# A change to a kernel

A Trainium2 kernel in raw Bass. Each change is traced through the code before it is run; then its result is given, and at the end why.

## The inputs

From the reference program:

~~~python
kernel_name = 'mk_flamingo_gated_d2_seqx_r4_b286a4'
~~~

The reference program's inputs, by name, type and shape:

~~~text
x: float32 [4, 1024, 256]
ctx_1024: float32 [4, 77, 256]
mask_BxS_ff1: float32 [4, 1024]
mask_BxS2_ik0: int32 [4, 77]
g_xattn: float32 [2]
g_ffn: float32 [2]
L0_xattn_Ws: float32 [256, 256]
L0_xattn_W: float32 [256, 256]
L0_xattn_w: float32 [256, 1]
L0_xattn_b: float32 [1, 256]
L0_xattn_Wcw: float32 [1, 256]
L0_xattn_bcw: float32 [1]
L0_xattn_Wcb: float32 [1, 256]
L0_xattn_bcb: float32 [1]
L0_ffn_W: float32 [256, 256]
L0_ffn_b: float32 [256]
L0_ffn_lora_down: float32 [4, 100]
L0_ffn_lora_up: float32 [50, 4]
L0_ffn_down_aux: float32 [100, 256]
L0_ffn_up_aux: float32 [256, 50]
L1_xattn_Wq: float32 [256, 256]
L1_xattn_bq: float32 [256]
L1_xattn_Wk: float32 [256, 256]
L1_xattn_bk: float32 [256]
L1_xattn_Wv: float32 [256, 256]
L1_xattn_bv: float32 [256]
L1_xattn_Wo: float32 [256, 256]
L1_xattn_bo: float32 [256]
L1_ffn_router_w: float32 [16, 256]
L1_ffn_bias: float32 [16]
L1_ffn_gate_w: float32 [16, 256, 256]
L1_ffn_up_w: float32 [16, 256, 256]
L1_ffn_down_w: float32 [16, 256, 256]
L1_ffn_sh_gate_w: float32 [256, 512]
L1_ffn_sh_up_w: float32 [256, 512]
L1_ffn_sh_down_w: float32 [512, 256]
~~~

## The kernel

This version passes the check below. Parts that the changes do not touch are left out, as marked.

~~~python
from contextlib import ExitStack
import numpy as np
import concourse.bass as bass
from concourse import mybir
F32 = mybir.dt.float32
F16 = mybir.dt.float16
I32 = mybir.dt.int32
ALU = mybir.AluOpType
ACT = mybir.ActivationFunctionType
AX = mybir.AxisListType.X
P = 128
D = 256
KC = D // P
B, S, TXT = 4, 1024, 77
TOK = 512
NT = TOK // P
STEPS = B * S // TOK
# ... lines 18 to 20 left out
PAIRS = HC * TXT
# ... lines 22 to 24 left out
GRP = -(-TXT // 4)
# ... lines 26 to 28 left out
NEG = -1e30
SCALE = 2.5
EPS = 1e-5
# ... lines 32 to 44 stand in the diff
        self.const, self.r, self.half = const, r, const % HALVES
    def at(self, per, k):
        return self.const * per + k if self.r is None else self.r * (2 * per) + (self.const * per + k)
    def batch_at(self, per, k):
        return self.batch() * per + k if self.r is None else self.r * per + (self.const // 2 * per + k)
    def batch(self):
        return self.const // 2 if self.r is None else self.r + self.const // 2
    def index(self):
        return self.const if self.r is None else self.r * 2 + self.const
class Chain:
    def __init__(self, eng, sem):
        self.eng, self.sem, self.n, self.per, self.at = eng, sem, 0, None, None
    def begin(self, at):
        self.at, self.n = at, 0
    def end(self):
        assert self.per in (None, self.n)
        self.per = self.n
    def link(self, ins):
        ins.then_inc(self.sem, 1)
        self.n += 1
        self.eng.wait_ge(self.sem, self.at(self.per or 0, self.n))
def build(nc, a, out):
    ctx = ExitStack()
    with ctx:
        ctx.enter_context(nc.allow_non_contiguous_dma(reason="small vectors and matrices, once"))
        def sb(name, shape, dt=F32):
            return ctx.enter_context(nc.sbuf_tensor(name, shape, dt))
        def sem(name):
            return ctx.enter_context(nc.semaphore(name))
# ... lines 74 to 76 left out
        down = sb("down", [P, 3, 2, KC, D], F16)
        W0h, W0l, W1h, W1l, Wqh, Wql, Wkh, Wkl, Wvh, Wvl, Woh, Wol = (
            sb(n, [P, KC, D], F16) for n in ("W0h", "W0l", "W1h", "W1l", "Wqh", "Wql",
                                             "Wkh", "Wkl", "Wvh", "Wvl", "Woh", "Wol"))
# ... lines 81 to 86 left out
        text_bias = sb("text_bias", [P, KC, B * TXT])
        scan_norm = sb("scan_norm", [P, 2, 2, NT])
        text_now = sb("text_now", [P, KC, TXT])
# ... lines 90 to 93 left out
        ctxT_hi, ctxT_lo = sb("ctxT_hi", [P, KC, B * TXT], F16), sb("ctxT_lo", [P, KC, B * TXT], F16)
        gains = sb("gains", [P, 4])
        bcol = sb("bcol", [P, KC])
# ... lines 97 to 106 left out
        xT_hi, xT_lo = sb("xT_hi", [P, KC, TOK], F16), sb("xT_lo", [P, KC, TOK], F16)
        eT_hi, eT_lo = sb("eT_hi", [P, 2, KC, TOK], F16), sb("eT_lo", [P, 2, KC, TOK], F16)
# ... lines 109 to 113 left out
        qT_hi, qT_lo = sb("qT_hi", [P, KC, TOK], F16), sb("qT_lo", [P, KC, TOK], F16)
# ... lines 115 to 121 left out
        hid_hi, hid_lo = sb("hid_hi", [P, 4, TOK], F16), sb("hid_lo", [P, 4, TOK], F16)
# ... lines 123 to 128 left out
        ctxT = work[:, 0:KC * B * TXT].rearrange("p (k t) -> p k t", k=KC)
# ... lines 130 to 149 left out
        rank_a = work[:, 0:512].bitcast(F16).rearrange("p (t e f) -> p t e f", t=NT, e=E)
        rank_b = work[:, 1024:1536].bitcast(F16).rearrange("p (t e f) -> p t e f", t=NT, e=E)
        rs = work[:, 2048:2048 + 11 * NT * E].rearrange("p (r t e) -> p r t e", r=11, t=NT)
# ... lines 153 to 160 stand in the diff
        psU = ctx.enter_context(nc.psum_tensor("psU", [P, 2, 512], F32))
        psY = ctx.enter_context(nc.psum_tensor("psY", [P, 2, D], F32))
        RHO = 2
        consts = sem("consts")
        x_loaded = sem("x_loaded")
        xscan_loaded = sem("xscan_loaded")
        stored = [sem("stored0"), sem("stored1")]
# ... lines 168 to 174 stand in the diff
            sem(n) for n in ("setup_pe", "setup_dve", "setup_act", "setup_chain", "pool_chain"))
        ctx8_ready, kv_ps, kv_hi, kv_lo, kv_chain = (
            sem(n) for n in ("ctx8_ready", "kv_ps", "kv_hi", "kv_lo", "kv_chain"))
        xn_scan, xT_scan, hi_scan, lo_scan = (sem(n) for n in ("xn_scan", "xT_scan", "hi_scan", "lo_scan"))
        feat_ready = sem("feat_ready")
# ... lines 180 to 185 left out
        h_ready = sem("h_ready")
        rho_part = sem("rho_part")
        rhoT_ready, rho_ps = sem("rhoT_ready"), sem("rho_ps")
        sm_sub, sm_exp = sem("sm_sub"), sem("sm_exp")
# ... lines 190 to 198 left out
        logit_ps, score_ready = sem("logit_ps"), sem("score_ready")
# ... lines 200 to 209 left out
        def expert(e, what):
            if e < E:
                return w256(a[f"L1_ffn_{what}_w"][e])
            s = e - E
            if what == "down":
# ... lines 215 to 231 stand in the diff
            if e >= 0:
                return ex, e
            return (Step(ex.const - 1, ex.r), e + EX) if ex.const else None
# ... lines 235 to 241 left out
        def kv_stage(i, sc, st):
            if st is None:
                return (sc, i - KV0) if sc and sc.const == 0 else (None, 0)
            return (st, i - KV) if st.half == 0 and st.const else (None, 0)
# ... lines 246 to 254 left out
        def _(sp):
            def load_x(st):
                if st.const:
                    sp.wait_ge(xn_ready, st.at(3, -2))
                sp.dma_start(xin[:, :, :], xv[st.index()]).then_inc(x_loaded, 16)
            def load_scan(st):
                if st.const:
                    sp.wait_ge(xn_scan, st.at(1, 0))
                sp.dma_start(xscan[:, :, :], xv[st.index()]).then_inc(xscan_loaded, 16)
            load_scan(Step(0))
            sp.dma_start(ctx_rows[0:TXT], a["ctx_1024"].rearrange("b t d -> t b d")).then_inc(text_loaded, 16)
            sp.dma_start(Ws, w256(a["L0_xattn_Ws"])).then_inc(text_loaded, 16)
            sp.dma_start(wcol[:, :], a["L0_xattn_w"].rearrange("(k p) o -> p (k o)", p=P)).then_inc(text_loaded, 16)
            sp.dma_start(bcol[:, :], a["L0_xattn_b"].rearrange("o (k p) -> p (k o)", p=P)).then_inc(text_loaded, 16)
            smalls = ["L0_xattn_W", "L0_ffn_W", "L1_xattn_Wk", "L1_xattn_Wv", "L1_xattn_Wq", "L1_xattn_Wo"]
            for n, name in enumerate(smalls):
                dst = small_stage[n].rearrange("p (k d) -> p k d", k=KC)
                sp.dma_start(dst, w256(a[name])).then_inc(small_loaded[n], 16)
            for n, name in enumerate(("Wcw", "Wcb")):
                sp.dma_start(wc_cols[:, n, :], a[f"L0_xattn_{name}"].rearrange("o (k p) -> p (o k)", p=P)).then_inc(wc_loaded, 16)
            for n, name in enumerate(("bcw", "bcb")):
                sp.dma_start(bc_row[:, n:n + 1], a[f"L0_xattn_{name}"].partition_broadcast(P)).then_inc(wc_loaded, 16)
            sp.dma_start(mask_int, a["mask_BxS2_ik0"].partition_broadcast(P)).then_inc(wc_loaded, 16)
            sp.dma_start(up_rows, a["L0_ffn_up_aux"].rearrange("(c p) u -> p c u", p=P)).then_inc(lora_loaded, 16)
            sp.dma_start(lora_dT[0:100], a["L0_ffn_lora_down"].rearrange("r d -> d r")).then_inc(lora_loaded, 16)
            sp.dma_start(lora_uT[0:4], a["L0_ffn_lora_up"].rearrange("u r -> r u")).then_inc(lora_loaded, 16)
            sp.dma_start(down_aux[0:100], a["L0_ffn_down_aux"]).then_inc(lora_loaded, 16)
            sp.dma_start(rw_rows[0:E], a["L1_ffn_router_w"].rearrange("e (k p) -> e k p", k=KC)).then_inc(lora_loaded, 16)
            for n, name in enumerate(("g_xattn", "g_ffn")):
                sp.dma_start(gains[:, 2 * n:2 * n + 2], a[name].partition_broadcast(P)).then_inc(rows_loaded, 16)
            for dst, name in ((bq, "L1_xattn_bq"), (bk, "L1_xattn_bk")):
                sp.dma_start(dst[:, :], a[name].rearrange("(k p) -> p k", p=P)).then_inc(rows_loaded, 16)
            for dst, name in ((b1_row, "L0_ffn_b"), (bo_row, "L1_xattn_bo"), (bv_row, "L1_xattn_bv"), (rbias, "L1_ffn_bias")):
# ... lines 288 to 318 stand in the diff
                    before = Step(ex.const - 1, ex.r)
                    sp.wait_ge(y_used, before.at(HID, HID))
# ... lines 321 to 336 stand in the diff
                sp.wait_ge(stored[h], 16 * B)
        @block.gpsimd
        def _(pool):
# ... lines 340 to 345 left out
            pool.wait_ge(text_loaded, 64)
            for k in range(KC):
                last = pool.tensor_tensor(wslide[:, k, 31:32], wslide[:, k, 31:32], wcol[:, k:k + 1], ALU.add)
            last.then_inc(consts, 1)
            cn.link(pool.memset(head_mask[:, :, :], 1.0))
            cn.link(pool.affine_select(out=head_mask[:, :, :], in_=head_mask[:, :, :], compare_op=ALU.is_ge, fill=0.0,
                                       base=0, pattern=[[-DH, HC], [0, TXT]], channel_multiplier=1))
            pool.affine_select(out=head_mask[:, :, :], in_=head_mask[:, :, :], compare_op=ALU.is_ge, fill=0.0,
                               base=DH - 1, pattern=[[DH, HC], [0, TXT]], channel_multiplier=-1).then_inc(consts, 1)
            cn.link(pool.memset(pair_mask[:, :, :, :], 1.0))
            cn.link(pool.affine_select(out=pair_mask[:, :, :, :], in_=pair_mask[:, :, :, :], compare_op=ALU.is_ge, fill=0.0,
                                       base=0, pattern=[[P, PCH], [-TXT, HC], [0, DH]], channel_multiplier=1))
            pool.affine_select(out=pair_mask[:, :, :, :], in_=pair_mask[:, :, :, :], compare_op=ALU.is_ge, fill=0.0,
                               base=TXT - 1, pattern=[[-P, PCH], [TXT, HC], [0, DH]], channel_multiplier=-1).then_inc(consts, 1)
            cn.link(pool.memset(head_sel[:, :, :, :], 0.0))
            pool.affine_select(out=head_sel[:, :, :, :], in_=head_sel[:, :, :, :], compare_op=ALU.not_equal, fill=1.0,
                               base=0, pattern=[[-HC, KC], [-1, HC], [0, TXT]], channel_multiplier=1).then_inc(consts, 1)
# ... lines 363 to 368 left out
            pool.memset(peakT[:, :], 0.0).then_inc(consts, 1)
            def slot(i, sc, st, ex):
# ... lines 371 to 377 stand in the diff
                if kst and 0 <= k0 < KVN:
                    for n in range(2 * k0, min(2 * (k0 + 1), 9)):
                        pool.wait_ge(kv_hi, kst.batch_at(9, n + 1))
                        lo, hi, src = kv_parts(n)
                        pool.tensor_tensor(lo, src, hi, ALU.subtract).then_inc(kv_lo, 1)
                if st is None:
                    return
                for m in range(2 * PCH):
                    if i == SCORE_SLOTS[m]:
# ... lines 387 to 393 stand in the diff
                for n, (lh, ll, rh, rl) in enumerate(terms):
                    pe.matmul(out_, lh, rh, start=n == 0, stop=False)
# ... lines 396 to 401 left out
            pe.wait_ge(text_loaded, 64)
            for b in range(B):
                for k in range(KC):
                    last = turn(psG[:, k, b * TXT:(b + 1) * TXT], ctx_rows[0:TXT, b, k * P:(k + 1) * P], TXT)
            last.then_inc(setup_pe, 1)
            pe.wait_ge(setup_dve, 1)
# ... lines 408 to 411 left out
            last.then_inc(setup_pe, 1)
            def setup_rest():
                pe.wait_ge(wc_loaded, 80)
                for n in range(2):
                    for k in range(KC):
                        last = pe.matmul(psG[:, n, 0:B * TXT], wc_cols[:, n, k:k + 1].to_broadcast([P, P]), ctxT[:, k, :],
                                         start=k == 0, stop=k == KC - 1)
                last.then_inc(setup_pe, 1)
                pe.wait_ge(lora_loaded, 80)
                for c in range(2):
                    pe.transpose(psY[0:50, 0, c * P:(c + 1) * P], up_rows[:, c, :], ident[:, :])
                for k in range(KC):
                    turn(psY[:, 1, 128 + k * E:128 + (k + 1) * E], rw_rows[0:E, k, :], E)
                pe.matmul(psF[0:4, 2, 0:D], lora_dT[0:100, :], down_aux[0:100, :], start=True, stop=True).then_inc(setup_pe, 1)
                pe.wait_ge(setup_dve, 4)
                pe.matmul(psF[0:50, 2, 0:D], lora_uT[0:4, 0:50], lora1[0:4, :], start=True, stop=True).then_inc(setup_pe, 1)
                pe.wait_ge(setup_dve, 5)
                pe.wait_ge(small_loaded[1], 16)
                wnat = small_stage[1].rearrange("p (o d) -> p o d", o=2)
                for k in range(KC):
                    pe.matmul(psU[:, k, 0:D], lora2[0:50, k * P:(k + 1) * P], up_auxT[0:50, :], start=True, stop=False)
                    for o in range(2):
                        last = pe.matmul(psU[:, k, o * P:(o + 1) * P], wnat[:, o, k * P:(k + 1) * P], ident[:, :],
                                         start=False, stop=o == 1)
                last.then_inc(setup_pe, 1)
            def gate_up(ex, q):
# ... lines 438 to 440 left out
                if ex.const == 0 and f == 0:
                    pe.wait_ge(split_done, 3 * e + 2)
# ... lines 443 to 448 left out
            def down_half(ex, e, hf):
# ... lines 450 to 454 left out
                for t in (2 * hf, 2 * hf + 1):
                    last = product(psY[:, t % 2], [(hid_hi[:, (2 * e + f) % 4, t * P:(t + 1) * P],
                                                    hid_lo[:, (2 * e + f) % 4, t * P:(t + 1) * P],
                                                    down[:, e % 3, 0, f], down[:, e % 3, 1, f]) for f in range(2)])
# ... lines 459 to 464 left out
            def rho_set(st, g, c):
                js = range(min(4, TXT - 4 * g))
                pe.wait_ge(h_ready, st.at(2 * TXT, 8 * g + (c + 1) * len(js)))
                for j in js:
                    n = 8 * g + c * len(js) + j
# ... lines 470 to 482 stand in the diff
                    for c in range(KC):
# ... lines 484 to 489 stand in the diff
                            if st.const == 0:
                                pe.wait_ge(consts, 2)
                            else:
# ... lines 493 to 499 stand in the diff
                    due = halves_at(ex, i)
                    if due:
# ... lines 502 to 504 left out
                if sc:
                    scan(i, sc)
                kst, k0 = kv_stage(i, sc, st)
# ... lines 508 to 514 stand in the diff
                        if n >= 2:
                            pe.wait_ge(kv_hi, kst.batch_at(9, n - 1))
                        if n < 4:
# ... lines 518 to 526 left out
                                                                      Wvh[:, k, :], Wvl[:, k, :]) for k in range(KC)])
                        last.then_inc(kv_ps, 1)
                if st is None:
# ... lines 530 to 547 stand in the diff
                    pe.wait_ge(lo_ready, st.at(8, 2))
                    for t in range(NT):
                        last = product(psF[:, t // 2, t % 2 * D:t % 2 * D + D],
                                       [(xT_hi[:, k, t * P:(t + 1) * P], xT_lo[:, k, t * P:(t + 1) * P],
# ... lines 552 to 554 left out
                if i == LN3T:
                    pe.wait_ge(xn_ready, st.at(3, 2))
                    transpose_x(xT_ps)
                if i == QPROJ:
                    pe.wait_ge(lo_ready, st.at(8, 4))
                    for c in range(KC):
                        product(psF[:, c], [(Wqh[:, k, c * P:(c + 1) * P], Wql[:, k, c * P:(c + 1) * P],
                                             xT_hi[:, k], xT_lo[:, k]) for k in range(KC)]).then_inc(q_ps, 1)
# ... lines 563 to 613 left out
                if i == WO:
                    pe.wait_ge(lo_ready, st.at(8, 6))
                    for t in range(NT):
                        last = product(psF[:, t // 2, t % 2 * D:t % 2 * D + D],
                                       [(xT_hi[:, k, t * P:(t + 1) * P], xT_lo[:, k, t * P:(t + 1) * P],
# ... lines 619 to 621 left out
                if i == LN4T:
                    pe.wait_ge(xn_ready, st.at(3, 3))
                    transpose_x(xT_ps)
                if i == ROUTE:
                    pe.wait_ge(lo_ready, st.at(8, 8))
                    for t in range(NT):
                        last = product(psF[:, 0, t * E:(t + 1) * E],
# ... lines 629 to 635 stand in the diff
        def _(act):
            def high_half(dst, ready, per, n, st, done):
# ... lines 638 to 643 stand in the diff
                        g, c = s // 2, s % 2
                        if s == 0:
                            act.wait_ge(feat_ready, st.at(1, 1))
                            if st.const == 0:
                                act.wait_ge(rows_loaded, 128)
                                act.activation(gains[:, :], gains[:, :], ACT.Tanh).then_inc(setup_act, 1)
                        js = range(min(4, TXT - 4 * g))
                        if s >= 2:
                            act.wait_ge(rho_part, st.at(SETS, s - 1))
                        for j in js:
                            n = 8 * g + c * len(js) + j
                            act.activation(tanh_tiles[:, n % HRING], feat[:, c], ACT.Tanh,
                                           bias=text_now[:, c, 4 * g + j:4 * g + j + 1]).then_inc(h_ready, 1)
            def slot(i, sc, st, ex):
                if sc:
                    scan(i, sc)
                if ex:
                    if i % 3 > 0:
                        q = 2 * (i // 3) + i % 3 - 1
                        act.wait_ge(g_done, ex.at(HID, q + 1))
                        if q >= 4 or ex.const:
# ... lines 665 to 667 left out
                        act.copy(hid_hi[:, q % 4], tile3[:, q % 3]).then_inc(ghi_done, 1)
                    if i % 3 < 2:
                        q = 2 * (i // 3) + i % 3
                        act.wait_ge(gu_ps, ex.at(HID, q + 1))
                        if q >= 3 or ex.const:
                            act.wait_ge(glo_done, ex.at(HID, q - 2))
# ... lines 674 to 681 stand in the diff
                    act.wait_ge(sm_sub, st.at(1, 1))
                    act.activation(sm[:, 2], sm[:, 1], ACT.Exp).then_inc(sm_exp, 1)
                if i == FILM:
# ... lines 685 to 688 left out
                if i == LN2T:
                    high_half(xT_hi, xT_ps, 8, 0, st, hi_ready)
                if i == LN3T:
                    high_half(xT_hi, xT_ps, 8, 1, st, hi_ready)
                if i == QPROJ:
                    for c in range(KC):
                        act.wait_ge(q32_ready, st.at(2, c + 1))
                        act.copy(qT_hi[:, c], xn_t[:, c]).then_inc(q_hi, 1)
# ... lines 697 to 706 left out
                if i == OT:
                    high_half(xT_hi, xT_ps, 8, 2, st, hi_ready)
                if i == LN4T:
                    if st.const >= 2:
                        act.wait_ge(gu_ps, st.at(HID, -HID))
                    high_half(eT_hi[:, st.half], xT_ps, 8, 3, st, hi_ready)
                if i == ROUTE:
# ... lines 714 to 720 stand in the diff
            su.begin(lambda per, k: k)
            fr = Chain(dve, front_chain)
            sn = Chain(dve, scan_chain)
            kv = Chain(dve, kv_chain)
            def split(ch, hi, lo, src):
                ch.link(dve.tensor_copy(hi, src))
                return dve.tensor_tensor(lo, src, hi, ALU.subtract)
# ... lines 728 to 743 stand in the diff
                    d = dst.rearrange("p (j i) -> p i j", j=4)
                    op(d[:, 0:whole, :], src[:, 0:4 * whole].rearrange("p (i j) -> p i j", j=4))
                    su.link(op(d[:, whole, 0:TXT - 4 * whole], src[:, 4 * whole:TXT]))
                dve.wait_ge(setup_pe, 3)
                dve.wait_ge(wc_loaded, 80)
                for b in range(B):
                    for n, dst in enumerate((coef_w, coef_b)):
                        by_slot(dst[:, b], psG[:, n, b * TXT:(b + 1) * TXT], lambda d, s: dve.tensor_copy(d, s))
                    by_slot(text_mask[:, b], mask_int[:, b],
                            lambda d, s: dve.tensor_scalar(d, s, 1.0, -NEG, ALU.subtract, ALU.mult))
                dve.wait_ge(setup_pe, 4)
                dve.tensor_copy(up_auxT[0:50, :], psY[0:50, 0, :])
                split(su, RWh[:, :, :], RWl[:, :, :], psY[:, 1, 128:128 + KC * E].rearrange("p (k e) -> p k e", k=KC))
                dve.tensor_copy(lora1[0:4, :], psF[0:4, 2, 0:D]).then_inc(setup_dve, 1)
                dve.wait_ge(setup_pe, 5)
                dve.tensor_copy(lora2[0:50, :], psF[0:50, 2, 0:D]).then_inc(setup_dve, 1)
                for n, (hi, lo) in ((2, (Wkh, Wkl)), (3, (Wvh, Wvl)), (4, (Wqh, Wql)), (5, (Woh, Wol))):
                    dve.wait_ge(small_loaded[n], 16)
                    split(su, hi[:, :, :], lo[:, :, :], small_stage[n].rearrange("p (k d) -> p k d", k=KC))
                dve.wait_ge(setup_pe, 6)
                split(su, W1h[:, :, :], W1l[:, :, :], psU[:, :, 0:D]).then_inc(setup_dve, 1)
                dve.wait_ge(setup_act, 1)
                dve.wait_ge(rows_loaded, 128)
                dve.tensor_scalar(b1_row[:, :], b1_row[:, :], gains[:, 2:3], None, ALU.mult)
                dve.tensor_scalar(bo_row[:, :], bo_row[:, :], gains[:, 1:2], None, ALU.mult)
                dve.tensor_scalar(bq[:, :], bq[:, :], float(DH) ** -0.5, None, ALU.mult)
                su.link(dve.memset(combine[:, :, :, E:EX], 0.5))
                su.link(dve.tensor_scalar(combine[:, :, :, E:EX], combine[:, :, :, E:EX], gains[:, 3:4], None, ALU.mult))
                dve.wait_ge(consts, 9)
            def split_expert(n):
                e, what = staged[n]
                dve.wait_ge(stage_loaded[n % 3], 16 * (n // 3 + 1))
                if what == "down":
                    if e >= 4:
                        dve.wait_ge(down_stored[e % 4], 32 * (e // 4))
                    hi, lo, src = hid_hi[:, e % 4], hid_lo[:, e % 4], stage[n % 3]
                else:
                    hi, lo = (gate_hi, gate_lo) if what == "gate" else (up_hi, up_lo)
                    hi, lo, src = hi[:, e], lo[:, e], stage[n % 3].rearrange("p (k d) -> p k d", k=KC)
                split(su, hi, lo, src).then_inc(split_done, 1)
            def moments(ch, src, norm):
                mean = norm[:, 0]
                for t in range(NT):
                    last = dve.bn_stats(stats[:, t, :], src[:, t, :])
                ch.link(last)
                dve.tensor_tensor(mean, stats[:, :, 1], stats[:, :, 4], ALU.add)
                dve.tensor_tensor(dif[:, :], stats[:, :, 1], stats[:, :, 4], ALU.subtract)
                ch.link(dve.tensor_tensor(veps[:, :], stats[:, :, 2], stats[:, :, 5], ALU.add))
                dve.tensor_scalar(mean, mean, 0.5, None, ALU.mult)
                dve.tensor_tensor(dif[:, :], dif[:, :], dif[:, :], ALU.mult)
                ch.link(dve.tensor_scalar(veps[:, :], veps[:, :], 1.0 / D, EPS, ALU.mult, ALU.add))
                ch.link(dve.scalar_tensor_tensor(out=veps[:, :], in0=dif[:, :], scalar=0.25, in1=veps[:, :],
                                                 op0=ALU.mult, op1=ALU.add))
            def inverse_root(ch, rstd):
                ch.link(dve.tensor_scalar(rstd.bitcast(I32), veps[:, :].bitcast(I32), -0.5, 1597463007.0,
                                          ALU.mult, ALU.add))
# ... lines 800 to 811 left out
            def low_half(hi, lo, ready, per, n, st, done):
                for c in range(KC):
                    dve.wait_ge(ready, st.at(per, 2 * n + c + 1))
                    dve.tensor_tensor(lo[:, c], psF[:, c], hi[:, c], ALU.subtract).then_inc(done, 1)
# ... lines 816 to 825 left out
            def route(part, st):
                score, biased = rs[:, 1], rs[:, 2]
                by = biased.rearrange("p t (g n) -> p t g n", g=NG)
                if part == 0:
                    dve.wait_ge(score_ready, st.at(1, 1))
# ... lines 831 to 860 left out
            def choose(st, score):
# ... lines 862 to 864 left out
                fr.link(dve.tensor_reduce(total, rs[:, 9], AX, ALU.add))
                fr.link(dve.tensor_scalar(total, total, 1e-20, None, ALU.add))
# ... lines 867 to 870 left out
            def add_y(ex, e, hf):
# ... lines 872 to 874 left out
                for t in (2 * hf, 2 * hf + 1):
                    xt = x[:, ex.half, t]
# ... lines 877 to 904 stand in the diff
                    due = halves_at(ex, i)
                    if due:
                        add_y(*due)
                    if k < 2:
                        q = 2 * e + k
                        dve.wait_ge(tanh_done, ex.at(HID, q + 1))
                        dve.scalar_tensor_tensor(out=tile3[:, q % 3], in0=tile3[:, q % 3], scalar=1.0, in1=psG[:, k],
                                                 op0=ALU.add, op1=ALU.mult).then_inc(v_done, 1)
                        dve.wait_ge(v_done, ex.at(HID, q + 1))
                        dve.tensor_tensor(tile3[:, q % 3], tile3[:, q % 3], psU[:, k], ALU.mult).then_inc(g_done, 1)
# ... lines 915 to 918 left out
                if sc:
                    scan(i, sc)
                kst, k0 = kv_stage(i, sc, st)
# ... lines 922 to 929 left out
                if kst and 0 <= k0 < KVN:
                    for n in range(2 * k0, min(2 * (k0 + 1), 9)):
                        lo, hi, tmp = kv_parts(n)
                        dve.wait_ge(kv_ps, kst.batch_at(9, n + 1))
                        if n >= 2:
                            dve.wait_ge(kv_lo, kst.batch_at(9, n - 1))
# ... lines 936 to 946 left out
                        dve.tensor_copy(hi, tmp).then_inc(kv_hi, 1)
# ... lines 948 to 953 left out
                if i == SOFT:
# ... lines 955 to 959 left out
                    dve.tensor_tensor(sm[:, 1], sm[:, 0], smax[:, :].unsqueeze(2).to_broadcast([P, NT, SL]),
                                      ALU.subtract).then_inc(sm_sub, 1)
# ... lines 962 to 1004 left out
                if i == QPROJ:
                    for c in range(KC):
                        dve.wait_ge(q_ps, st.at(2, c + 1))
                        dve.tensor_scalar(xn_t[:, c], psF[:, c], float(DH) ** -0.5, bq[:, c:c + 1], ALU.mult,
                                          ALU.add).then_inc(q32_ready, 1)
                    for c in range(KC):
                        dve.wait_ge(q_hi, st.at(2, c + 1))
                        dve.tensor_tensor(qT_lo[:, c], xn_t[:, c], qT_hi[:, c], ALU.subtract).then_inc(q_lo, 1)
# ... lines 1013 to 1035 left out
                if i == OT:
                    low_half(xT_hi, xT_lo, hi_ready, 8, 2, st, lo_ready)
                if i == WO:
                    for j in range(2):
                        dve.wait_ge(wo_ps, st.at(2, j + 1))
                        xj = xs[:, 2 * j:2 * j + 2].rearrange("p t d -> p (t d)")
                        last = dve.scalar_tensor_tensor(out=xj, in0=psF[:, j], scalar=gains[:, 1:2], in1=xj,
                                                        op0=ALU.mult, op1=ALU.add)
                    fr.link(last)
                if i == LN4T:
                    low_half(eT_hi[:, st.half], eT_lo[:, st.half], hi_ready, 8, 3, st, lo_ready)
                if ROUTE <= i < SLOTS:
# ... lines 1048 to 1054 stand in the diff
          "L0_xattn_Ws", "L0_xattn_W", "L0_xattn_w", "L0_xattn_b", "L0_xattn_Wcw", "L0_xattn_bcw",
          "L0_xattn_Wcb", "L0_xattn_bcb", "L0_ffn_W", "L0_ffn_b", "L0_ffn_lora_down", "L0_ffn_lora_up",
          "L0_ffn_down_aux", "L0_ffn_up_aux", "L1_xattn_Wq", "L1_xattn_bq", "L1_xattn_Wk", "L1_xattn_bk",
# ... lines 1058 to 1073 left out
~~~

## The check

Each version is built for the chip and then run in the instruction-level simulator with its race detector on. The run must end, and the outputs must be finite and agree with the reference within bounds. A version can fail by a data race, a semaphore race, a deadlock, NaN or inf, wrong values, a read of memory that it has not written, or a refusal by the build. The simulator fills memory that was never written with NaN and refuses most reads of bytes that still belong to an earlier tile.

## Change 1, to the kernel above

~~~diff
--- before.py
+++ after.py
@@ -32,13 +32,15 @@
 HRING = 8
 SETS = 2 * GRP
 SLOTS = 3 * EX
-LN1, LN1T, FEAT = 0, 3, 5
+NORM1, NORM1T, FEAT = 0, 3, 5
+PRELUDE = SLOTS - 1 - FEAT
 SOFT, FILM, KV, KVN, X1, LN2, LN2T, LIN, LN3, LN3T, QPROJ, PEAK, PEAKT, SCORES, PV, OT, WO, LN4, LN4T, ROUTE = (
     1, 4, 7, 5, 8, 9, 12, 14, 15, 18, 20, 22, 30, (31, 36), (35, 41), 42, 44, 45, 48, 50)
 PEAK_SLOTS = [PEAK + u for u in range(NT * KC)]
 SCORE_SLOTS = [first + k // 2 for first in SCORES for k in range(PCH)]
-BUSY = (SCORES[0], SCORES[0] + 1, SCORES[1], SCORES[1] + 1, OT, LN4T)
-TANH_SLOTS = [i for i in range(7, 53) if i not in BUSY]
+BUSY = (LN2T, LN3T, QPROJ, SCORES[0], SCORES[0] + 1, SCORES[0] + 2, SCORES[1], SCORES[1] + 1, OT, LN4T,
+        PRELUDE + NORM1T)
+TANH_SLOTS = [i for i in range(1, SLOTS - 2) if i not in BUSY]
 KV0 = 20
 class Step:
     def __init__(self, const, r=None):
@@ -153,8 +155,10 @@
         xn_t = xn[:, :, :].rearrange("p a b -> p (a b)").rearrange("p (c t) -> p c t", c=2)
         xn_o = xn[:, :, :].rearrange("p t (c h d) -> p c t h d", c=KC, h=HC)
         stage = [tile3[:, n, :] for n in range(3)]
-        stage2 = down[:, :, :, :, :].rearrange("p r a b c -> p r (a b c)")
-        small_stage = stage + [stage2[:, n, :].bitcast(F32) for n in range(3)]
+        stage += [down[:, n].rearrange("p a b c -> p (a b c)").bitcast(F32) for n in range(3)]
+        small_stage = [t[:, h].rearrange("p k t -> p (k t)").bitcast(F32) for t in (eT_hi, eT_lo) for h in range(2)]
+        small_stage += [t[:, :, :].rearrange("p k t -> p (k t)").bitcast(F32) for t in (qT_hi, qT_lo)]
+        RING = len(stage)
         down_tmp = [(hid_hi, hid_lo, n) for n in range(4)]
         psF = ctx.enter_context(nc.psum_tensor("psF", [P, 3, 512], F32))
         psG = ctx.enter_context(nc.psum_tensor("psG", [P, 2, 512], F32))
@@ -168,7 +172,7 @@
         text_loaded, wc_loaded, lora_loaded, rows_loaded = (
             sem(n) for n in ("text_loaded", "wc_loaded", "lora_loaded", "rows_loaded"))
         small_loaded = [sem(f"small_loaded{n}") for n in range(6)]
-        stage_loaded = [sem(f"stage_loaded{n}") for n in range(3)]
+        stage_loaded = [sem(f"stage_loaded{n}") for n in range(RING)]
         split_done = sem("split_done")
         down_stored = [sem(f"down_stored{n}") for n in range(4)]
         setup_pe, setup_dve, setup_act, setup_chain, pool_chain = (
@@ -215,17 +219,22 @@
                 return w256(a["L1_ffn_sh_down_w"][s * D:(s + 1) * D, :])
             return w256(a[f"L1_ffn_sh_{what}_w"][:, s * D:(s + 1) * D])
         staged = [(e, what) for e in range(EX) for what in ("gate", "up", "down")]
-        def run(eng, slot):
+        def run(eng, prelude, slot):
             def side_by_side(sc, mi, ex):
                 for i in range(SLOTS):
                     slot(i, sc, mi, ex)
+                    if prelude and sc and i >= PRELUDE and not (sc.const == STEPS - 1 and sc.r is None):
+                        prelude(i - PRELUDE, Step(sc.const + 1, sc.r))
+            if prelude:
+                for j in range(FEAT + 1):
+                    prelude(j, Step(0))
             side_by_side(Step(0), None, None)
             side_by_side(Step(1), Step(0), None)
             side_by_side(Step(2), Step(1), Step(0))
-            side_by_side(Step(3), Step(2), Step(1))
             with eng.Fori(0, STEPS // 2 - 2) as r:
+                side_by_side(Step(3, r), Step(2, r), Step(1, r))
                 side_by_side(Step(4, r), Step(3, r), Step(2, r))
-                side_by_side(Step(5, r), Step(4, r), Step(3, r))
+            side_by_side(Step(STEPS - 1), Step(STEPS - 2), Step(STEPS - 3))
             side_by_side(None, Step(STEPS - 1), Step(STEPS - 2))
             side_by_side(None, None, Step(STEPS - 1))
         def earlier(ex, e):
@@ -288,31 +297,29 @@
                 sp.dma_start(dst[:, :], a[name].partition_broadcast(P)).then_inc(rows_loaded, 16)
             load_scan(Step(1))
             load_x(Step(0))
-            sp.wait_ge(setup_dve, 6)
-            for n in range(len(staged) + 3):
-                if n >= 3:
-                    sp.wait_ge(split_done, n - 2)
-                    e, what = staged[n - 3]
+            for n in range(len(staged) + RING):
+                if n >= RING:
+                    sp.wait_ge(split_done, n - RING + 1)
+                    e, what = staged[n - RING]
                     if what == "down":
                         src = down_tmp[e % 4]
                         sp.dma_start(down_dram[e, :, 0:TOK], src[0][:, e % 4, :]).then_inc(down_stored[e % 4], 16)
                         sp.dma_start(down_dram[e, :, TOK:2 * TOK], src[1][:, e % 4, :]).then_inc(down_stored[e % 4], 16)
                 if n < len(staged):
                     e, what = staged[n]
-                    sp.dma_start(stage[n % 3].rearrange("p (k d) -> p k d", k=KC), expert(e, what)).then_inc(stage_loaded[n % 3], 16)
+                    sp.dma_start(stage[n % RING].rearrange("p (k d) -> p k d", k=KC), expert(e, what)).then_inc(stage_loaded[n % RING], 16)
             for n in range(4):
                 sp.wait_ge(down_stored[n], 32 * len(range(n, EX, 4)))
             def load_down(st, e):
                 if e < 3:
-                    if st.const > 0 or st.r is not None:
+                    if st.const:
                         sp.wait_ge(y_ps, st.at(HID, 2 * (e - 3) + 2))
                 else:
                     sp.wait_ge(y_ps, st.at(HID, 2 * (e - 3) + 2))
                 sp.dma_start(down[:, e % 3].rearrange("p a b c -> p (a b c)"), down_dram[e]).then_inc(down_loaded[e % 3], 16)
-            def rest(ex, scan=True):
-                if scan:
-                    sc = Step(ex.const + 2, ex.r)
-                    load_scan(sc)
+            def rest(ex, load_next_scan=True, load_middle=True):
+                if load_next_scan:
+                    load_scan(Step(ex.const + 3, ex.r))
                 for e in range(3):
                     load_down(ex, e)
                 if ex.const:
@@ -321,16 +328,17 @@
                     sp.dma_start(ov[before.index()], x[:, before.half]).then_inc(stored[before.half], 16)
                 for e in range(3, EX):
                     load_down(ex, e)
-                    if e == 6 and scan:
-                        load_x(sc)
+                    if e == 6 and load_middle:
+                        load_x(Step(ex.const + 2, ex.r))
+            load_scan(Step(2))
             load_x(Step(1))
             rest(Step(0))
-            rest(Step(1))
             with sp.Fori(0, STEPS // 2 - 2) as r:
+                rest(Step(1, r))
                 rest(Step(2, r))
-                rest(Step(3, r))
-            rest(Step(STEPS - 2), scan=False)
-            rest(Step(STEPS - 1), scan=False)
+            rest(Step(STEPS - 3), load_next_scan=False)
+            rest(Step(STEPS - 2), load_next_scan=False, load_middle=False)
+            rest(Step(STEPS - 1), load_next_scan=False, load_middle=False)
             sp.wait_ge(y_used, STEPS * HID)
             sp.dma_start(ov[STEPS - 1], x[:, 1]).then_inc(stored[1], 16)
             for h in range(2):
@@ -371,7 +379,7 @@
                 if ex and i % 3 > 0:
                     q = 2 * (i // 3) + i % 3 - 1
                     pool.wait_ge(ghi_done, ex.at(HID, q + 1))
-                    if q >= 4 or ex.const or ex.r is not None:
+                    if q >= 4 or ex.const:
                         pool.wait_ge(y_ps, ex.at(HID, 2 * (q // 2) - 2))
                     pool.tensor_tensor(hid_lo[:, q % 4], tile3[:, q % 3], hid_hi[:, q % 4], ALU.subtract).then_inc(glo_done, 1)
                 kst, k0 = kv_stage(i, sc, st)
@@ -387,7 +395,7 @@
                         k, rows = m % PCH, ROWS[m % PCH]
                         pool.wait_ge(p_hi_ready, st.at(2 * PCH, m + 1))
                         pool.tensor_tensor(p_lo[0:rows, k], p32[0:rows, m % 2], p_hi[0:rows, k], ALU.subtract).then_inc(p_lo_ready, 1)
-            run(pool, slot)
+            run(pool, None, slot)
         @block.tensor
         def _(pe):
             def product(out_, terms):
@@ -470,13 +478,15 @@
                     last = pe.matmul(psF[32 * j:32 * j + 32, RHO, :], wslide[:, c, 31 - g:63 - g], tanh_tiles[:, n % HRING],
                                      start=g == 0 and c == 0, stop=c == 1 and 4 * (g + 1) + j >= TXT)
                 last.then_inc(rho_part, 1)
-            def scan(i, st):
-                if i == LN1T:
+            def prelude(j, st):
+                if j == NORM1T:
                     pe.wait_ge(xn_scan, st.at(1, 1))
-                    if st.const:
-                        pe.wait_ge(sm_sub, st.at(1, 0))
+                    if st.const == 1:
+                        pe.wait_ge(kv_hi, 9)
+                    if st.const >= 2:
+                        pe.wait_ge(score_ready, st.at(1, -1))
                     transpose_x(xT_scan)
-                if i == FEAT:
+                if j == FEAT:
                     if st.const == 0:
                         pe.wait_ge(setup_dve, 3)
                     pe.wait_ge(lo_scan, st.at(2, 2))
@@ -484,6 +494,7 @@
                         last = product(psF[:, c], [(W0h[:, k, c * P:(c + 1) * P], W0l[:, k, c * P:(c + 1) * P],
                                                     xT_hi[:, k], xT_lo[:, k]) for k in range(KC)])
                     last.then_inc(feat_ps, 1)
+            def scan(i, st):
                 for s in range(SETS):
                     if i == TANH_SLOTS[s] + 1:
                         if s == 0:
@@ -493,7 +504,7 @@
                                 pe.wait_ge(rhoT_ready, st.at(1, 0))
                         rho_set(st, s // 2, s % 2)
             def slot(i, sc, st, ex):
-                if sc and sc.const == 0 and i == FEAT + 1:
+                if sc and sc.const == 0 and i == 0:
                     setup_rest()
                 if ex:
                     k = i % 3
@@ -508,7 +519,10 @@
                 if kst and 0 <= k0 < KVN:
                     if k0 == 0:
                         pe.wait_ge(ctx8_ready, kst.batch_at(1, 1))
-                        pe.wait_ge(feat_ready, kst.at(1, 2) if kst.const else 1)
+                        if kst.const:
+                            pe.wait_ge(sm_sub, kst.at(1, 1))
+                        else:
+                            pe.wait_ge(feat_ready, 1)
                     flat_hi = ctx8_hi.rearrange("p k h t -> p k (h t)")
                     flat_lo = ctx8_lo.rearrange("p k h t -> p k (h t)")
                     for n in range(2 * k0, min(2 * (k0 + 1), 9)):
@@ -530,18 +544,18 @@
                     return
                 if i == SOFT:
                     pe.wait_ge(rhoT_ready, st.at(1, 1))
-                    if st.const:
+                    if st.const < STEPS - 1:
+                        pe.wait_ge(feat_ready, st.at(1, 2))
+                    else:
                         pe.wait_ge(score_ready, st.at(1, 0))
-                    else:
-                        pe.wait_ge(kv_hi, 9)
                     for t in range(NT):
                         last = turn(psF[:, 0, t * P:(t + 1) * P], rhoT[:, t * P:(t + 1) * P])
                     last.then_inc(rho_ps, 1)
                 if i == LN2T:
                     if st.half == 0 and st.const:
                         pe.wait_ge(kv_hi, st.batch_at(9, 9))
-                    elif st.const < STEPS - 1:
-                        pe.wait_ge(feat_ready, st.at(1, 2))
+                    else:
+                        pe.wait_ge(sm_sub, st.at(1, 1))
                     pe.wait_ge(xn_ready, st.at(3, 1))
                     transpose_x(xT_ps)
                 if i == LIN:
@@ -629,7 +643,7 @@
                                        [(eT_hi[:, st.half, k, t * P:(t + 1) * P], eT_lo[:, st.half, k, t * P:(t + 1) * P],
                                          RWh[:, k, :], RWl[:, k, :]) for k in range(KC)])
                     last.then_inc(logit_ps, 1)
-            run(pe, slot)
+            run(pe, prelude, slot)
             for e, hf in last_halves:
                 down_half(Step(STEPS - 1), e, hf)
         @block.scalar
@@ -638,6 +652,9 @@
                 for c in range(KC):
                     act.wait_ge(ready, st.at(per, 2 * n + c + 1))
                     act.copy(dst[:, c], psF[:, c]).then_inc(done, 1)
+            def prelude(j, st):
+                if j == NORM1T:
+                    high_half(xT_hi, xT_scan, 2, 0, st, hi_scan)
             def scan(i, st):
                 for s in range(SETS):
                     if i == TANH_SLOTS[s]:
@@ -674,8 +691,6 @@
                         else:
                             act.wait_ge(split_done, len(staged))
                         act.activation(tile3[:, q % 3], psG[:, q % 2], ACT.Tanh, scale=0.5).then_inc(tanh_done, 1)
-                if sc and i == LN1T:
-                    high_half(xT_hi, xT_scan, 2, 0, sc, hi_scan)
                 if st is None:
                     return
                 if i == SOFT + 1:
@@ -714,7 +729,7 @@
                     act.wait_ge(logit_ps, st.at(1, 1))
                     act.activation(rs[:, 0], psF[:, 0, 0:NT * E].rearrange("p (t e) -> p t e", t=NT), ACT.Tanh,
                                    scale=0.5).then_inc(score_ready, 1)
-            run(act, slot)
+            run(act, prelude, slot)
         @block.vector
         def _(dve):
             su = Chain(dve, setup_chain)
@@ -728,16 +743,17 @@
             su.link(dve.memset(coef_w[:, :, :], 0.0))
             su.link(dve.memset(coef_b[:, :, :], 0.0))
             su.link(dve.memset(text_mask[:, :, :], -3e38))
-            dve.wait_ge(setup_pe, 1)
-            su.link(dve.tensor_copy(ctxT, psG[:, :, 0:B * TXT]))
-            split(su, ctxT_hi[:, :, :], ctxT_lo[:, :, :], ctxT).then_inc(setup_dve, 1)
-            dve.wait_ge(setup_pe, 2)
-            dve.wait_ge(text_loaded, 64)
-            for c in range(KC):
-                last = dve.tensor_scalar(text_bias[:, c, :], psU[:, c, 0:B * TXT], bcol[:, c:c + 1], None, ALU.add)
-            last.then_inc(setup_dve, 1)
-            dve.wait_ge(small_loaded[0], 16)
-            split(su, W0h[:, :, :], W0l[:, :, :], small_stage[0].rearrange("p (k d) -> p k d", k=KC)).then_inc(setup_dve, 1)
+            def setup_text():
+                dve.wait_ge(setup_pe, 1)
+                su.link(dve.tensor_copy(ctxT, psG[:, :, 0:B * TXT]))
+                split(su, ctxT_hi[:, :, :], ctxT_lo[:, :, :], ctxT).then_inc(setup_dve, 1)
+                dve.wait_ge(setup_pe, 2)
+                dve.wait_ge(text_loaded, 64)
+                for c in range(KC):
+                    last = dve.tensor_scalar(text_bias[:, c, :], psU[:, c, 0:B * TXT], bcol[:, c:c + 1], None, ALU.add)
+                last.then_inc(setup_dve, 1)
+                dve.wait_ge(small_loaded[0], 16)
+                split(su, W0h[:, :, :], W0l[:, :, :], small_stage[0].rearrange("p (k d) -> p k d", k=KC)).then_inc(setup_dve, 1)
             def setup_rest():
                 def by_slot(dst, src, op):
                     whole = TXT // 4
@@ -877,28 +893,30 @@
                     last = dve.scalar_tensor_tensor(out=xt, in0=psY[:, t % 2], scalar=combine[:, ex.half, t, e:e + 1],
                                                     in1=xt, op0=ALU.mult, op1=ALU.add)
                 last.then_inc(y_used, 1)
-            def scan(i, st):
-                if i == 0:
+            def prelude(j, st):
+                if j == NORM1:
                     sn.begin(st.at)
-                if i == LN1:
-                    sn.link(dve.tensor_copy(text_now[:, :, :], text_bias[:, :, bass.ds(st.batch() * TXT, TXT)]))
                     dve.wait_ge(xscan_loaded, st.at(16, 16))
                     moments(sn, xscan, scan_norm[:, st.half])
-                if i == LN1 + 1:
+                if j == NORM1 + 1:
                     normalise(sn, xscan, scan_norm[:, st.half], xn_scan)
-                if i == LN1T:
+                    if st.const == 0:
+                        setup_text()
+                if j == NORM1T:
                     low_half(xT_hi, xT_lo, hi_scan, 2, 0, st, lo_scan)
-                if i == FEAT:
+                if j == FEAT:
+                    if st.const:
+                        dve.wait_ge(h_ready, st.at(2 * TXT, 0))
+                    dve.tensor_copy(text_now[:, :, :], text_bias[:, :, bass.ds(st.batch() * TXT, TXT)])
                     dve.wait_ge(feat_ps, st.at(1, 1))
                     dve.tensor_copy(feat[:, :, :], psF[:, 0:KC]).then_inc(feat_ready, 1)
-                if st.const == 0 and i == FEAT + 1:
-                    setup_rest()
-                if st.const == 0 and i > FEAT + 1:
-                    n0 = FEAT + 2
-                    for n in range(len(staged) * (i - n0) // (SLOTS - n0), len(staged) * (i + 1 - n0) // (SLOTS - n0)):
+                    sn.end()
+            def scan(i, st):
+                if st.const == 0:
+                    if i == 0:
+                        setup_rest()
+                    for n in range(len(staged) * i // (SLOTS - 3), min(len(staged) * (i + 1) // (SLOTS - 3), len(staged))):
                         split_expert(n)
-                if i == SLOTS - 1:
-                    sn.end()
             def slot(i, sc, st, ex):
                 if ex:
                     e, k = i // 3, i % 3
@@ -1048,7 +1066,7 @@
                     route(i - ROUTE, st)
                 if i == SLOTS - 1:
                     fr.end()
-            run(dve, slot)
+            run(dve, prelude, slot)
             for e, hf in last_halves:
                 add_y(Step(STEPS - 1), e, hf)
 INPUTS = ["x", "ctx_1024", "mask_BxS2_ik0", "g_xattn", "g_ffn",
~~~

### Trace

1. The hunks in order.
- Constants: `PRELUDE = SLOTS - 1 - FEAT`, a longer `BUSY`, and `TANH_SLOTS` over `range(1, SLOTS - 2)`.
- Staging: `stage` grows from 3 tiles (tile3) to 6 (tile3, then `down[:, 0..2]`). `small_stage` moves to eT_hi, eT_lo, qT_hi, qT_lo. `RING = len(stage)` = 6.
- `stage_loaded` becomes RING semaphores.
- `run` takes a `prelude`, and its loop bodies start one step earlier.
- SP: the wait on `setup_dve` 6 goes, the stage loop uses RING, and `rest` and the load order change.
- Pool: the `ex.r is not None` term goes, and `run(pool, None, slot)`.
- PE: norm transpose and FEAT move to `prelude`; setup_rest moves to slot 0; psF waits change (kv_hi, score_ready, sm_sub, feat_ready).
- ACT: high_half for the scan moves to `prelude`.
- DVE: `setup_text` becomes a function called inside the prelude; text_now is written at FEAT; setup_rest runs at slot 0; `split_expert` calls are spread over SLOTS - 3 slots.

2. Slot counts. The old TANH_SLOTS has 53 - 7 = 46 values less 6 busy, which is 40, equal to SETS = 2 * 20. ROUTE = 50 and the old last value 52 fit SLOTS = 54 (EX = 18). The new range 1..51 has 51 values. BUSY holds 12, 18, 20, 31, 32, 33, 36, 37, 42, 48 and 48 + 3 = 51, eleven in all, leaving 40. The last tanh is slot 50 and its rho_set is slot 51, issued before prelude(3). The counts close.

3. Pipeline steps. STEPS = 8, so Fori runs r = 0, 1. Scans run 0, 1, 2, then 3, 4 (r = 0), 5, 6 (r = 1), then 7. Experts run 0, then 1, 2, 3, 4, then 5, 6, 7. Preludes are 0 up front, then 1, 2, 3, then 4, 5, 6, 7; `sc.const == STEPS - 1 and sc.r is None` stops a ninth. Step(3, r).batch() is r + 1, as index 2r + 3 needs. Every expert step in the loop has const at least 1, so dropping `ex.r is not None` loses nothing.

4. First prelude. DVE waits xscan_loaded 16, runs moments and normalise, then setup_text, which waits setup_pe 1 and 2. PE issues both increments before `run`, needing text_loaded and setup_dve 1. Can PE block DVE here? setup_dve 1 follows setup_pe 1 inside setup_text, and SP issues the needed loads before its first wait, apart from loads that need nothing of these. NORM1T follows on PE, ACT and DVE through xT_scan, hi_scan and lo_scan. FEAT waits setup_dve 3, which W0's split gives. SP's load_scan(Step(1)) waits xn_scan 1, given in this prelude. It moves on.

5. text_now. `dve.tensor_copy(text_now...)` has no increment of its own; the copy of feat behind it increments feat_ready, and the Trainium skill's tensor page calls the Vector queue strict FIFO. The write waits `h_ready, st.at(2 * TXT, 0)`, all tanh reads of earlier steps. text_bias was written before the linked, waited copy in W0's split. No fault here.

6. setup_rest. PE waits setup_dve 4 and 5; DVE waits setup_pe 3, 4, 5, 6 and then setup_act 1. ACT gives setup_act in its scan s == 0, now slot 1, after feat_ready 1 and rows_loaded 128, neither depending on setup_rest. DVE then waits consts 9 from pool. lora2's read of psF bank 2 increments setup_dve 5, awaited by PE before any rho_set writes that bank. DVE leaves setup_rest.

7. small_stage. eT_hi[:, h] holds 2 * 512 fp16 = 2048 bytes = 512 fp32 = KC * D, so the views fit. Their first other writers are ACT at QPROJ and LN4T of step 0, in a later side_by_side, behind DVE's q32_ready and hi/lo handshakes. No overwrite appears in the printed lines.

8. The stage ring, writer side. SP with RING = 6: n = 0..5 load stage[0..5] at once, each on its own `stage_loaded[n % RING]`. For n = 6, `sp.wait_ge(split_done, n - RING + 1)` waits 1, then stage[0] is loaded and stage_loaded[0] becomes 32. n = 7 waits 2, n = 8 waits 3 and first stores expert 0's down. n = 12 waits split_done 7 and would bring stage_loaded[0] to 48.

9. The stage ring, reader side. Does split_expert follow the new ring? It stands between the hunk at old line 743 and the one at 877, printed and untouched: `dve.wait_ge(stage_loaded[n % 3], 16 * (n // 3 + 1))`, with `src` taken from `stage[n % 3]`. RING appears nowhere in it.

10. Both run by hand.
- n = 0, 1, 2: DVE waits stage_loaded[0], [1], [2] at 16; all met, and split_done reaches 3.
- n = 3: DVE waits stage_loaded[0] ≥ 32. SP's load 6 gives that, needing split_done 1. DVE reads stage[0], which now holds staged[6], not staged[3] in stage[3]; the value is wrong. split_done 4.
- n = 4 and 5: stage_loaded[1] and [2] ≥ 32, given by loads 7 and 8, which need split_done 2 and 3. split_done 6.
- n = 6: DVE waits stage_loaded[0] ≥ 48. The only third increment is SP's load 12, which waits split_done ≥ 7. split_done is 6, and the seventh increment is n = 6's own.

SP goes on through n = 11 (wait 6, met) and stands at n = 12. DVE stands at n = 6. Each waits for the other for ever.

11. When it is met. The slot rule puts n up to 54 * (i + 1) // 51, so n = 6 falls in slot 6 of the first side_by_side, before any output is stored. No other engine increments stage_loaded or split_done.

12. Could a race be reported earlier? Load 6 into stage[0] follows split_done 1, the end of split 0's reads, and DVE's n = 3 reads stage[0] only after 32, when load 6 has landed in full. Load 12 never goes out. The two loads on stage_loaded[0] are separated by split_done, so neither increment is ambiguous. stage[3..5] are written once and never read. Stores of hid_hi and hid_lo wait split_done 3 and 6, behind the splits that fill them. Meanwhile ACT and PE run tanh and rho sets, ordered by h_ready and rho_part, until they need DVE again. PE's first kv products at slot 20 write psF only after feat_ready 1.

13. Weighing. The ring mismatch is certain on every schedule: `stage_loaded[n % 3]` against `stage_loaded[n % RING]`. It first makes wrong weights at n = 3, but those reach no output, because the cyclic wait at n = 6 stops the run first. The pipeline, prelude and text_now changes showed nothing that would be met sooner. The forecast is a deadlock between SP and the Vector engine in the first pass.

Verdict before the run: it deadlocks (chance of passing: 2 in 100).

### Result

The version deadlocked.

~~~text
DeadlockException: Deadlock detected!
simulate(): machine quiescent with 41 timeline(s) still parked — deadlock:
  core 0 I-107: parked on SemWait { wait: SyncWait { sync_type: semaphore, id: 121, ant_name: Some("split_done"), wait_mode: sem_ge_imm, wait_value: Some(7), wait_reg: None }, receive_overhead_ns: 0 }
  core 0 I-11613: parked on SemWait { wait: SyncWait { sync_type: semaphore, id: 148, ant_name: Some("rho_part"), wait_mode: sem_ge_imm, wait_value: Some(18), wait_reg: None }, receive_overhead_ns: 8 }
  core 0 I-14923: parked on SemWait { wait: SyncWait { sync_type: semaphore, id: 115, ant_name: Some("stage_loaded0"), wait_mode: sem_ge_imm, wait_value: Some(48), wait_reg: None }, receive_overhead_ns: 7 }
[cut]
~~~

## Trying a fix

Step 10 found this fault. I-107 is SP at load 12, wanting `split_done` 7; I-14923 is DVE at split 6, wanting `stage_loaded0` 48. I-11613, at `rho_part` 18, is ACT's set 19, likely behind PE's first kv stage, which wants DVE.

~~~diff
--- before.py
+++ after.py
@@ -789,12 +789,12 @@
             def split_expert(n):
                 e, what = staged[n]
-                dve.wait_ge(stage_loaded[n % 3], 16 * (n // 3 + 1))
+                dve.wait_ge(stage_loaded[n % RING], 16 * (n // RING + 1))
                 if what == "down":
                     if e >= 4:
                         dve.wait_ge(down_stored[e % 4], 32 * (e // 4))
-                    hi, lo, src = hid_hi[:, e % 4], hid_lo[:, e % 4], stage[n % 3]
+                    hi, lo, src = hid_hi[:, e % 4], hid_lo[:, e % 4], stage[n % RING]
                 else:
                     hi, lo = (gate_hi, gate_lo) if what == "gate" else (up_hi, up_lo)
-                    hi, lo, src = hi[:, e], lo[:, e], stage[n % 3].rearrange("p (k d) -> p k d", k=KC)
+                    hi, lo, src = hi[:, e], lo[:, e], stage[n % RING].rearrange("p (k d) -> p k d", k=KC)
                 split(su, hi, lo, src).then_inc(split_done, 1)
             def moments(ch, src, norm):
~~~

Split n now reads the tile that load n filled, and split 6 waits for 32 on `stage_loaded[0]`, which load 6 gives after `split_done` 1. All 54 splits match 54 loads, nine per tile. The tiles in `down` are reused only after every `down_stored` wait. The risk left is a fault in the moved preludes or psF waits that the deadlock hid; the printed counts close, but many lines are left out. Chance of passing: 85 in 100.

The patched version passed the check.

The run confirms that the patch cures the fault in the simulator (not run on a chip): splits and loads share one ring of six. It gives up nothing of the change and adds no order. Setting `RING` to 3 would give up the deeper ring. "reused only after every `down_stored` wait" is false for the ring: loads 9, 10 and 11 already refill the tiles in `down`, behind `split_done` 4, 5 and 6. That PE stood at its first kv stage rests partly on left-out lines and stays likely.

## Why change 1 failed

The deciding rule is the code's own counting: the split that reads load n must use load n's tile, semaphore and wait count. Before the change both sides counted by 3, and SP refilled a tile only after the split that had read it. A chip would hang too, because the waits are ordinary semaphore waits that nothing else satisfies (not run).

The trace in hindsight. The trace's forecast was right, by the real cause; steps 9 and 10 decided it.

Step 12 is false in "stage[3..5] are written once": loads 9, 10 and 11 wait `split_done` 4, 5 and 6, all met, so each of these tiles is written twice before the stop.

The failing run also settles that no race was reported before the hang. Step 5's reading, that the increment on the `feat` copy covers `text_now`, could not be tested for later steps there. The patched version ran through every prelude and passed, with no race reported.

Step 7 spoke of handshakes that are partly in left-out lines. It is also inexact in naming ACT alone as the first other writer, and step 0 for all: the Vector engine writes `qT_lo` and `eT_lo`, and half 1 of `eT_hi` and `eT_lo` is first written in step 1.

To carry over. When a staging ring changes its depth, check that the consumer's buffer index, semaphore index and wait count all use the new depth, and run producer and consumer by hand past the first wrap of both depths.
